# A change to a kernel

A Trainium2 kernel in raw Bass. Each change is traced through the code before it is run; then its result is given, and at the end why.

## The inputs

From the reference program:

~~~python
kernel_name = 'mk_decoder_postln_d1_seqx_r4_9ef18f'
~~~

The reference program's inputs, by name, type and shape:

~~~text
x: float32 [16, 128, 256]
ctx_1024: float32 [16, 128, 256]
L0_attn_wq_lin: float32 [256, 256]
L0_attn_bq_lin: float32 [256]
L0_attn_wk_lin: float32 [256, 256]
L0_attn_bk_lin: float32 [256]
L0_attn_wv_lin: float32 [256, 256]
L0_attn_bv_lin: float32 [256]
L0_attn_wq_loc: float32 [256, 256]
L0_attn_bq_loc: float32 [256]
L0_attn_wk_loc: float32 [256, 256]
L0_attn_bk_loc: float32 [256]
L0_attn_wv_loc: float32 [256, 256]
L0_attn_bv_loc: float32 [256]
L0_attn_wo: float32 [256, 256]
L0_attn_bo: float32 [256]
L0_attn_wg1: float32 [768, 256]
L0_attn_bg1: float32 [256]
L0_attn_wg2: float32 [256, 256]
L0_attn_bg2: float32 [256]
L0_attn_rel_bias: float32 [129, 16]
L0_attn_ln_g: float32 [256]
L0_attn_ln_b: float32 [256]
L0_xattn_Wq: float32 [256, 256]
L0_xattn_Wk: float32 [256, 256]
L0_xattn_Wv: float32 [256, 256]
L0_xattn_Wo: float32 [256, 256]
L0_ffn_router_weight: float32 [32, 256]
L0_ffn_router_bias: float32 [32]
L0_ffn_gate_w: float32 [32, 128, 256]
L0_ffn_up_w: float32 [32, 128, 256]
L0_ffn_down_w: float32 [32, 256, 128]
L0_ffn_shared_gate_w: float32 [256, 256]
L0_ffn_shared_up_w: float32 [256, 256]
L0_ffn_shared_down_w: float32 [256, 256]
~~~

## The kernel

This version passes the check below. Parts that the changes do not touch are left out, as marked.

~~~python
from contextlib import ExitStack
import concourse.bass as bass
import numpy as np
from concourse import mybir
F32 = mybir.dt.float32
F16 = mybir.dt.float16
ALU = mybir.AluOpType
ACT = mybir.ActivationFunctionType
AX_X = mybir.AxisListType.X
U32 = mybir.dt.uint32
P = 128
D = 256
# ... lines 13 to 20 left out
NE = 32
# ... lines 22 to 24 left out
EI = 128
EW = 6 * EI
ROUTE_SCALE = 2.5
NT = NB * TOPK + NE
CAP = NB * P + P
# ... lines 30 to 35 left out
QK_SCALE = float(HD) ** -0.5
# ... lines 37 to 50 left out
W_PIECES = [(0, c, WCHUNK) for c in range(0, W1COLS, WCHUNK)] + [(1, c, 228) for c in range(0, W2COLS, 228)]
# ... lines 52 to 77 left out
def decoder_kernel(nc, x, ctx_t, wcat, vecs, rowvecs, rel_bias, consts, masks, experts, rbias_d, out):
    es = ExitStack()
    with es:
# ... lines 81 to 86 left out
        banks = [es.enter_context(nc.psum_tensor(f"bank{i}", [P, 512], F32)) for i in range(8)]
# ... lines 88 to 111 left out
        with ExitStack() as st:
# ... lines 113 to 172 left out
            def pieces_at(i, table):
                return table.get(i, ())
# ... lines 175 to 208 left out
            with nc.Block() as block:
                @block.sync
                def _(sp):
# ... lines 212 to 219 left out
                    for c, (t, col, width) in enumerate(W_PIECES):
                        wait_split(sp, c - WB)
                        sp.dma_start(wst[:, c % WB, :, 0:width], w_tiles[:, :, t * W1COLS + col:t * W1COLS + col + width]).then_inc(w_in[c % WB], 16)
# ... lines 223 to 228 left out
                def _(pool):
# ... lines 230 to 240 left out
                    def low_part(c):
                        t, col, width = W_PIECES[c]
                        pool.wait_ge(w_hi_done, c + 1)
                        cs = slice(col, col + width)
                        pool.tensor_tensor(w_parts[1][t][:, :, cs], wst[:, c % WB, :, 0:width], w_parts[0][t][:, :, cs], ALU.subtract
# ... lines 246 to 266 left out
                    def ma(n):
                        if live(n):
# ... lines 269 to 271 left out
                            pool.tensor_tensor(gt[:, s], gt[:, s], ldif[:, s], ALU.mult).then_inc(mixa, 1)
# ... lines 273 to 323 left out
                    def kmh(n):
                        if live(n):
# ... lines 326 to 328 left out
                            for b in range(2):
                                pool.tensor_scalar(k_hi[:, s, :, b], kfull[:, s, 0], parq[:, b:b + 1], None, ALU.mult).then_inc(khi_r, 1)
                    def kml(n):
                        if live(n):
# ... lines 333 to 335 left out
                            for b in range(2):
                                pool.tensor_scalar(k_lo[:, s, :, b], kfull[:, s, 1], parq[:, b:b + 1], None, ALU.mult).then_inc(klo_r, 1)
# ... lines 338 to 355 left out
                def _(act):
                    def high_part(c):
                        t, col, width = W_PIECES[c]
                        act.wait_ge(w_in[c % WB], 16 * (c // WB + 1))
                        act.activation(w_parts[0][t][:, :, col:col + width], wst[:, c % WB, :, 0:width], ACT.Copy).then_inc(w_hi_done, 1)
# ... lines 361 to 482 left out
                def _(dve):
                    def low_part(c):
                        t, col, width = W_PIECES[c]
                        dve.wait_ge(w_hi_done, c + 1)
                        cs = slice(col, col + width)
                        dve.tensor_tensor(w_parts[1][t][:, :, cs], wst[:, c % WB, :, 0:width], w_parts[0][t][:, :, cs], ALU.subtract
# ... lines 489 to 492 left out
                    dve.tensor_scalar(halfbg2[:], vec[:, V_BG2:V_BG2 + 2], 0.5, None, ALU.mult).then_inc(halfbg_ready, 1)
                    dve.tensor_scalar(parq[:], par[:], QK_SCALE, None, ALU.mult).then_inc(parq_ready, 1)
                    dve.tensor_scalar(bo2[:, 0], rows[:, 3 * D:4 * D], 1.0, None, ALU.mult).then_inc(bo_ready, 1)
# ... lines 496 to 508 left out
                    def xn_(n):
                        if live(n):
# ... lines 511 to 513 left out
                            dve.tensor_scalar(xn[:, s], xs[:, n], mv[:, s, 0:1], rstd[:, s], ALU.subtract, ALU.mult).then_inc(xn_ready, 1)
# ... lines 515 to 578 left out
                    def lw1(n):
                        if live(n):
# ... lines 581 to 583 left out
                            dve.tensor_tensor(lw[:, s, 1].rearrange("p (h d) -> p h d", h=NH), o_heads[:, :, 0:HD],
                                              rsum[:, s].unsqueeze(2).to_broadcast([P, NH, HD]), ALU.mult).then_inc(pv_rd, 1)
                    def lw0(n):
                        if live(n):
# ... lines 588 to 596 left out
                            dve.tensor_scalar(lw[:, s, 0], room["NUM"][:, 0:D], rden[:, s], None, ALU.mult).then_inc(emptied["NUM"], 1)
                    def yt_(n):
                        if live(n):
# ... lines 600 to 602 left out
                            dve.scalar_tensor_tensor(yt[:, s], xs[:, n], 4.0, room["WO"][:, 0:D], ALU.mult, ALU.add).then_inc(emptied["WO"], 1)
# ... lines 604 to 612 left out
                    def x1(n):
                        if live(n):
                            s = n % 2
                            dve.wait_ge(ln2_rstd, n + 1)
                            dve.tensor_scalar(xs[:, n], yt[:, s], mv2[:, s, 0:1], rstd2[:, s], ALU.subtract, ALU.mult).then_inc(x1_ready, 1)
# ... lines 618 to 642 left out
                def _(pe):
# ... lines 644 to 682 left out
                    def token_major(n, u, col, width):
                        if live(n):
# ... lines 685 to 687 left out
                            for hp, w in ((0, w_hi), (0, w_lo), (1, w_hi)):
                                for k in range(KT):
                                    last = pe.matmul(room[u][:, 0:width], hT[:, n, hp, k], w[:, k, col:col + width], start=t == 0, stop=t == 5)
                                    t += 1
                            last.then_inc(filled[u], 1)
                    def feature_major(n, u, col):
                        if live(n):
                            wait_turn(pe, u, n)
                            pe.wait_ge(hTlo_ready, n + 1)
                            for m in range(KT):
                                t = 0
                                for w, hp in ((w_hi, 0), (w_lo, 0), (w_hi, 1)):
                                    for k in range(KT):
                                        last = pe.matmul(room[u][:, m * P:(m + 1) * P], w[:, k, col + m * P:col + (m + 1) * P], hT[:, n, hp, k],
# ... lines 702 to 739 left out
                    def gate1(n):
                        if live(n):
# ... lines 742 to 745 left out
                            pe.wait_ge(lwlo_r, n + 1)
                            for m in range(KT):
                                t = 0
                                for w, hp in ((w_hi, 0), (w_lo, 0), (w_hi, 1)):
                                    for k in range(6):
                                        part = (lwT_hi, lwT_lo)[hp][:, s, k] if k < 4 else hT[:, n, hp, k - 4]
                                        col = C_WG1 + (k // 2) * D + m * P
                                        last = pe.matmul(room["Z1"][:, m * P:(m + 1) * P], w[:, k % 2, col:col + P], part, start=t == 0, stop=t == 17)
                                        t += 1
                            last.then_inc(filled["Z1"], 1)
                    def gate2(n):
                        if live(n):
                            s = n % 2
                            wait_turn(pe, "Z2", n)
                            pe.wait_ge(z1lo_r, n + 1)
                            for m in range(KT):
                                t = 0
                                for w, z in ((w_hi, z1_hi), (w_lo, z1_hi), (w_hi, z1_lo)):
                                    for k in range(KT):
                                        last = pe.matmul(room["Z2"][:, m * P:(m + 1) * P], w[:, k, C_WG2 + m * P:C_WG2 + (m + 1) * P], z[:, s, k],
                                                         start=t == 0, stop=t == 5)
                                        t += 1
                            last.then_inc(filled["Z2"], 1)
                    def out_proj(n):
                        if live(n):
                            s = n % 2
                            wait_turn(pe, "WO", n)
                            pe.wait_ge(mixlo_r, n + 1)
                            for part in range(2):
                                pe.matmul(room["WO"][:, 0:D], share[:], bo2[:, part], start=part == 0, stop=False)
                            t = 0
                            for m_, w in ((mix_hi, w_hi), (mix_hi, w_lo), (mix_lo, w_hi)):
                                for k in range(KT):
                                    last = pe.matmul(room["WO"][:, 0:D], m_[:, s, k], w[:, k, C_WO:C_WO + D], start=False, stop=t == 5)
                                    t += 1
                            last.then_inc(filled["WO"], 1)
                    for i in range(NB + 10):
                        h_T(i)
                        gate2(i - 8)
                        weighted(i - 6, 2)
                        transposed(i - 5, 0)
                        weighted(i - 6, 3)
                        feature_major(i - 4, "PJ3", C_QLIN)
                        transposed(i - 5, 1)
                        gate1(i - 7)
                        scores(i - 4, 0)
                        transposed(i - 5, 2)
                        weighted(i - 5, 0)
                        kv(i - 5)
                        transposed(i - 5, 3)
                        weighted(i - 5, 1)
                        branches_T(i - 6)
                        feature_major(i - 3, "PJ5", C_KLOC)
                        token_major(i - 3, "PJ1", C_KVLIN, 2 * D)
                        numerator(i - 5)
                        out_proj(i - 10)
                        feature_major(i - 2, "PJ4", C_QLOC)
                        scores(i - 4, 2)
                        token_major(i - 3, "PJ2", C_VLOC, D)
        nc.all_engine_barrier()
        nc.clear_and_free_semaphores(stage_sems[lasting:])
        nc.all_engine_barrier()
        c = Shared()
        c.sem, c.banks, c.x_rows, c.y_rows = sem, banks, x_rows, y_rows
        c.xs, c.xT, c.w_hi, c.w_lo = xs, hT, w2_hi, w2_lo
# ... lines 811 to 816 stand in the diff
        c.padrow, c.padded = padrow, padded
        c.scattered = [sem(f"scattered{k}") for k in range(RR)]
        kept = len(stage_sems)
        cross_attention(nc, c, ctx_t, experts, consts, rbias_d, out)
        nc.all_engine_barrier()
        nc.clear_and_free_semaphores(stage_sems[kept:])
        nc.all_engine_barrier()
        expert_layer(nc, c, consts, out)
class Shared:
    pass
def chain(eng, sem, per, n):
    done = [0]
    def link(instruction):
        done[0] += 1
        instruction.then_inc(sem, 1)
        eng.wait_ge(sem, per * n + done[0])
        assert done[0] <= per
    return link
def half(h, p, lag):
    return h + (p - lag) // 2
def cross_attention(nc, c, ctx_t, experts, consts, rbias_d, out):
    sem, banks, xs, w_hi, w_lo, ident, par, neghalf = c.sem, c.banks, c.xs, c.w_hi, c.w_lo, c.ident, c.par, c.neghalf
    ctx_tiles = ctx_t.rearrange("(k p) (b t) -> p k b t", p=P, t=P)
    shared = c
    with ExitStack() as st:
        def s2(name, shape, dt=F32):
            return st.enter_context(nc.sbuf_tensor(name, shape, dt))
        cst = s2("cst", [P, 2, KT, P])
        c_hi = s2("c_hi", [P, 2, KT, P], F16)
        c_lo = s2("c_lo", [P, 2, KT, P], F16)
        x1 = s2("x1", [P, 2, 2, D], F16)
        x1T = s2("x1T", [P, 2, 2, KT, P], F16)
        xq_hi = s2("xq_hi", [P, 2, KT, P], F16)
        xq_lo = s2("xq_lo", [P, 2, KT, P], F16)
        xk_hi = s2("xk_hi", [P, 2, KT, 2, P], F16)
        xk_lo = s2("xk_lo", [P, 2, KT, 2, P], F16)
        xv_hi = s2("xv_hi", [P, 2, NH, HD + 1], F16)
        xv_lo = s2("xv_lo", [P, 2, NH, HD + 1], F16)
        scx = s2("scx", [P, NG, GH, P])
        mnx = s2("mnx", [P, 2, NG, GH])
        pTx_hi = s2("pTx_hi", [P, 2, GH, P], F16)
        pTx_lo = s2("pTx_lo", [P, 2, GH, P], F16)
        rsx = s2("rsx", [P, 2, NH])
        ao = s2("ao", [P, 2, D])
        aox = s2("aox", [P, 2, 2, D], F16)
        aT = s2("aT", [P, 2, 2, KT, P], F16)
        xstats = s2("xstats", [P, 2, 6])
        xmv = s2("xmv", [P, 2, 2])
        xvar = s2("xvar", [P, 2, 1])
        xrstd = s2("xrstd", [P, 2, 1])
        o_bank, shared_banks = banks[4], banks[0:4] + banks[5:8]
        o_heads = o_bank[:, 0:NH * (HD + 1)].rearrange("p (h d) -> p h d", h=NH)
        LAGS = {"TX": 6, "XPV": 3, "S0": 3, "S1": 3, "XT2": 5, "P3": 4, "CN": 7, "LG": 6, "XWO": 5, "S2": 3, "S3": 3, "P1": 3,
                "XT": 0, "P0": 3, "XPK": 2, "P2": 3, "XPQ": 1}
        ORDERS = [["TX", "CN", "P0"],
                  ["S2", "P2"],
                  ["XPV", "LG", "S3"],
                  ["P3", "P1"],
                  ["S1", "XT"],
                  ["XT2", "XWO", "XPQ"],
                  ["S0", "XPK"]]
        room = {u: shared_banks[[u in order for order in ORDERS].index(True)] for u in LAGS}
        sc_bank, pT_bank = [room[f"S{g}"] for g in range(NG)], [room[f"P{g}"] for g in range(NG)]
        x2_ready = sem("x2_ready")
        filled = {u: sem(f"xps_{u}") for u in LAGS}
# ... lines 882 to 891 left out
        east = s2("east", [P, 2, EW])
# ... lines 893 to 937 left out
        with nc.Block() as block:
            @block.sync
            def _(sp):
# ... lines 941 to 965 left out
            def _(pool):
# ... lines 967 to 979 left out
                def we_low(n, k):
                    if live(n):
                        pool.wait_ge(we_hi_done[k], n + 1)
                        pool.tensor_tensor(shared.we_lo[:, n * 2 + k], east[:, k], shared.we_hi[:, n * 2 + k], ALU.subtract).then_inc(we_lo_done[k], 1)
# ... lines 984 to 999 left out
                def scatter(n, k):
                    if live(n):
# ... lines 1002 to 1006 left out
                        pool.indirect_dma_start(shared.x_rows, bass.IndirectOffsetOnAxis(ap=slot_ix[:, n, k:k + 1], axis=0),
# ... lines 1008 to 1021 left out
            def _(act):
# ... lines 1023 to 1038 left out
                def we_high(n, k):
                    if live(n):
                        act.wait_ge(we_in[k], 16 * (n + 1))
                        act.activation(shared.we_hi[:, n * 2 + k], east[:, k], ACT.Copy).then_inc(we_hi_done[k], 1)
# ... lines 1043 to 1119 left out
            def _(dve):
# ... lines 1121 to 1135 left out
                def xk_low(n):
                    if live(n):
                        wait(dve, xsc_ps[NG - 1], n - 1)
                        dve.wait_ge(xkhi_r, 2 * (n + 1))
                        for b in range(2):
                            dve.scalar_tensor_tensor(xk_lo[:, n % 2, :, b], features("XPK"), par[:, b:b + 1], xk_hi[:, n % 2, :, b],
                                                     ALU.mult, ALU.subtract).then_inc(emptied["XPK"], 1)
                def xq_low(n):
                    if live(n):
                        dve.wait_ge(xqhi_r, n + 1)
                        dve.scalar_tensor_tensor(xq_lo[:, n % 2], features("XPQ"), -QK_SCALE, xq_hi[:, n % 2], ALU.mult, ALU.subtract
# ... lines 1147 to 1156 left out
                def ao_(n):
                    if live(n):
                        dve.wait_ge(xpv_rec, n + 1)
                        wait(dve, aolo_r, n - 1)
                        dve.tensor_tensor(ao[:, n % 2].rearrange("p (h d) -> p h d", h=NH), o_heads[:, :, 0:HD],
                                          rsx[:, n % 2].unsqueeze(2).to_broadcast([P, NH, HD]), ALU.mult).then_inc(xpv_rd, 1)
# ... lines 1163 to 1171 left out
                def x2(n):
                    if live(n):
                        s = n % 2
                        dve.wait_ge(xln_rstd, n + 1)
                        dve.tensor_scalar(xs[:, n], room["XWO"][:, 0:D], xmv[:, s, 0:1], xrstd[:, s], ALU.subtract, ALU.mult).then_inc(x2_ready, 1)
# ... lines 1177 to 1194 left out
                def picks(n):
                    if live(n):
# ... lines 1197 to 1201 left out
                        link(dve.tensor_tensor(cand[:, s, 0:NE].rearrange("p (g e) -> p g e", g=NGRP),
                                               sfc[:, s].rearrange("p (g e) -> p g e", g=NGRP),
                                               gmask[:, s].unsqueeze(2).to_broadcast([P, NGRP, EG]), ALU.mult))
# ... lines 1205 to 1213 left out
                def weights(n):
                    if live(n):
                        s = n % 2
                        link = chain(dve, weight_step, WEIGHT_STEPS, n)
                        link(dve.scalar_tensor_tensor(wraw[:, s], cout[:, s, 0:NE], TAKEN, score[:, s], ALU.is_equal, ALU.mult,
# ... lines 1219 to 1221 left out
                        link(dve.tensor_scalar(wt[:, s], wraw[:, s], winv[:, s], ROUTE_SCALE, ALU.mult, ALU.mult))
                def places(n):
                    if live(n):
# ... lines 1225 to 1229 left out
                        link(dve.tensor_tensor(ykey[:, s], slots[:, s], selc[:, s], ALU.mult))
# ... lines 1231 to 1239 left out
                def payload(n):
                    if live(n):
# ... lines 1242 to 1245 left out
                        link(dve.tensor_tensor(wpick[:, s], wpick[:, s], wt[:, s].unsqueeze(1).to_broadcast([P, TOPK, NE]), ALU.mult))
# ... lines 1247 to 1272 left out
            def _(pe):
# ... lines 1274 to 1278 left out
                def products(u, lhs, rhs, tiles, width, first=True):
                    for m in range(tiles):
                        t = 0
                        for x_, y_ in ((0, 0), (0, 1), (1, 0)):
                            for k in range(KT):
                                last = pe.matmul(room[u][:, m * width:(m + 1) * width], lhs(x_, k, m), rhs(y_, k, m),
# ... lines 1285 to 1287 left out
                def flip(u, source):
                    for part in range(2):
                        for k in range(KT):
                            last = pe.transpose(flipped(u)[:, part, k], source[:, part, k * P:(k + 1) * P], shared.ident16[:])
# ... lines 1292 to 1332 left out
                            last = pe.transpose(pT_bank[g][:, j * P:(j + 1) * P], scx[:, g, j], ident[:])
                        last.then_inc(xpT_ps[g], 1)
                def weighted(n, g):
                    if live(n):
                        s = n % 2
                        pe.wait_ge(xpT_rd[g], n + 1)
                        if g == 0:
                            pe.wait_ge(emptied["XPV"], n + 1)
                            wait(pe, xpv_rd, n)
                        for j, h in enumerate(group_heads(g)):
                            for k, (pp, vv) in enumerate(((pTx_hi, xv_hi), (pTx_hi, xv_lo), (pTx_lo, xv_hi))):
                                last = pe.matmul(o_bank[:, h * (HD + 1):(h + 1) * (HD + 1)], pp[:, g % 2, j], vv[:, s, h],
                                                 start=k == 0, stop=k == 2)
                        last.then_inc(xpv_ps, 1)
                def ao_T(n):
                    if live(n):
                        wait_turn(pe, "XT2", n)
                        pe.wait_ge(aolo_r, n + 1)
                        flip("XT2", aox[:, n % 2])
                def out_proj(n):
                    if live(n):
                        wait_turn(pe, "XWO", n)
                        pe.wait_ge(emptied["XT2"], n + 1)
                        pe.matmul(room["XWO"][:, 0:D], ident[:], xs[:, n], start=True, stop=False)
                        products("XWO", lambda s, k, m: aT[:, n % 2, s, k], lambda s, k, m: W[s][:, k, C_XO:C_XO + D], 1, D, first=False)
                def x2_T(n):
                    if live(n):
                        wait_turn(pe, "TX", n)
                        pe.wait_ge(xhl_lo, n + 1)
                        flip("TX", xhl[:, n % 4])
                def logits(n):
                    if live(n):
                        wait_turn(pe, "LG", n)
                        pe.wait_ge(emptied["TX"], n + 1)
                        t = 0
                        for x_, y_ in ((0, 0), (0, 1), (1, 0)):
                            for k in range(KT):
                                last = pe.matmul(room["LG"][:, 0:NE], shared.xT[:, n, x_, k], W[y_][:, k, C_RT:C_RT + NE], start=t == 0, stop=t == 5)
                                t += 1
                        last.then_inc(filled["LG"], 1)
                def counts(n):
                    if live(n):
                        wait_turn(pe, "CN", n)
                        pe.wait_ge(mask_step, MASK_STEPS * (n + 1))
                        pe.matmul(room["CN"][:, 0:NE], shared.tri[:], selc[:, n % 2], start=True, stop=True)
                        pe.matmul(room["CN"][:, NE:2 * NE], shared.ones[:], selc[:, n % 2], start=True, stop=True).then_inc(filled["CN"], 1)
                for i in range(NB + 7):
                    x2_T(i - 6)
                    v_proj(i - 3)
                    scores(i - 3, 0)
                    ao_T(i - 5)
                    weighted(i - 4, 1)
                    transposed(i - 4, 3)
                    counts(i - 7)
                    logits(i - 6)
                    out_proj(i - 5)
                    scores(i - 3, 2)
                    weighted(i - 4, 2)
                    weighted(i - 4, 3)
                    transposed(i - 3, 1)
                    x1_T(i)
                    transposed(i - 3, 0)
                    k_proj(i - 2)
                    transposed(i - 3, 2)
                    q_proj(i - 1)
# ... lines 1398 to 1406 stand in the diff
    U = 4
    G = 16
    YO = 6
    REGS = 16
    LAG3 = 6
    YS = 4
    with ExitStack() as st:
        def s3(name, shape, dt=F32):
            return st.enter_context(nc.sbuf_tensor(name, shape, dt))
        known = s3("known", [P, 1 + NE])
        place = known[:, 0:1]
        thr = s3("thr", [P, NB - 1])
        over = s3("over", [P, NE, NB - 1])
        PADC = NE // 2
        cnt = s3("cnt", [P, NE])
        ntile = s3("ntile", [P, NE])
        cums = s3("cums", [P, 2, PADC + NE])
        after = s3("after", [P, NE])
        taken = s3("taken", [P, NE])
        used = s3("used", [P, 1])
        block = s3("block", [P, 1])
        owner = s3("owner", [P, 1])
        diag = s3("diag", [P, 2, P])
        tile_e = s3("tile_e", [P, P], U32)
        tile_row = s3("tile_row", [P, P], U32)
        fill_row = s3("fill_row", [P, NE], U32)
        xg = s3("xg", [P, G, RW], U32)
        yo = s3("yo", [P, YO, D])
        with ExitStack() as before_tail:
            def s3t(name, shape, dt=F32):
                return before_tail.enter_context(nc.sbuf_tensor(name, shape, dt))
            sgate = s3t("sgate", [P, 2, KT, CW])
            shid = s3t("shid", [P, 2, KT, CW])
            sh_hi = s3t("sh_hi", [P, 2, KT, CW], F16)
            sh_lo = s3t("sh_lo", [P, 2, KT, CW], F16)
            gT = s3t("gT", [P, U, 2, KT, P], F16)
            eg = s3t("eg", [P, U, EI])
            eh = s3t("eh", [P, U, EI])
            eh_hi = s3t("eh_hi", [P, U, EI], F16)
            eh_lo = s3t("eh_lo", [P, U, EI], F16)
        yg = s3("yg", [P, YS, TOPK * D])
        ypair = s3("ypair", [P, 2, 2 * D])
        yquad = s3("yquad", [P, 2, D])
        ysum = s3("ysum", [P, 4, D])
        fin = s3("fin", [P, 4, D])
        fstats = s3("fstats", [P, 2, 6])
        fmv = s3("fmv", [P, 4, 2])
        fvar = s3("fvar", [P, 2, 1])
        frstd = s3("frstd", [P, 2, 1])
        k_in = sem("k_in")
        pads = sem("pads")
        fill_r, filled = sem("fill_r"), sem("filled")
        tab_step, tab_ps, tab_ready = sem("tab_step"), sem("tab_ps"), sem("tab_ready")
        sg_ps, su_ps, sd_ps = sem("sg_ps"), sem("su_ps"), sem("sd_ps")
        sg_r, shid_r, shhi_r, shlo_r, sacc_r = sem("sg_r"), sem("shid_r"), sem("shhi_r"), sem("shlo_r"), sem("sacc_r")
        gathered = [sem(f"gathered{k}") for k in range(G)]
        gt_ps, gt_r = sem("gt_ps"), sem("gt_r")
        gu_ps, eg_r, eh_r, ehhi_r, ehlo_r = sem("gu_ps"), sem("eg_r"), sem("eh_r"), sem("ehhi_r"), sem("ehlo_r")
        dn_ps, yo_r = sem("dn_ps"), sem("yo_r")
        stored = [sem(f"stored{k}") for k in range(YO)]
        y_in = [sem(f"y_in{k}") for k in range(YS)]
        pair_r, quad_r, ysum_r = sem("pair_r"), sem("quad_r"), sem("ysum_r")
        f_stat, f_mv, f_var, f_rstd, fin_r = sem("f_stat"), sem("f_mv"), sem("f_var"), sem("f_rstd"), sem("fin_r")
        sent = [sem(f"sent{k}") for k in range(4)]
        G_BANK, U_BANK, D_BANK = banks[0:2], banks[2:4], banks[4:6]
        TAB_BANK = banks[6]
# ... lines 1473 to 1476 left out
        with nc.Block() as block_:
            @block_.sync
            def _(sp):
                sp.dma_start(known[:], consts[:, 2 * P + NE:2 * P + 2 * NE + 1]).then_inc(k_in, 16)
                sp.wait_ge(fill_r, 1)
                for half_ in range(2):
                    _, rows = nc.values_load_multi_w_load_instructions(
                        fill_row[0:1, half_ * NE // 2:(half_ + 1) * NE // 2], engines=[mybir.EngineType.SP], min_val=0, max_val=NE * CAP - P,
                        skip_runtime_bounds_check_because="an expert's rows start at a multiple of CAP and are at most CAP - P")
                    for v in rows:
                        sp.dma_start(c.x_rows[bass.ds(v, P), :], c.padrow[:]).then_inc(filled, 16)
# ... lines 1488 to 1492 left out
                for n in range(NT):
                    if n == NE:
                        sp.wait_ge(tab_ready, 2)
                    if n >= NE and n % G == 0:
                        _, rows = nc.values_load_multi_w_load_instructions(
                            tile_row[0:1, n - NE:n - NE + G], engines=[mybir.EngineType.SP], min_val=0, max_val=NE * CAP,
                            skip_runtime_bounds_check_because="the table's rows are at most NE * CAP")
# ... lines 1500 to 1502 left out
                    sp.dma_start(xg[:, n % G], c.x_rows[bass.ds(rows[n % G] if n >= NE else rows[n], P), :]).then_inc(gathered[n % G], 16)
# ... lines 1504 to 1512 left out
            def _(pool):
                pool.memset(cums[:, :, 0:PADC], 0.0).then_inc(pads, 1)
                for n in range(NT):
                    pool.wait_ge(yo_r, n + 1)
                    pool.indirect_dma_start(c.y_rows, bass.IndirectOffsetOnAxis(ap=xg_word(U32, n % G, 0), axis=0),
# ... lines 1518 to 1523 left out
                        pool.tensor_tensor(ypair[:, n % 2], yg[:, n % YS, 0:2 * D], yg[:, n % YS, 2 * D:4 * D], ALU.add).then_inc(pair_r, 1)
                    n = i - 2
                    if live(n):
                        pool.wait_ge(f_var, n + 1)
                        wait(pool, fin_r, n - 1)
                        pool.tensor_tensor(frstd[:, n % 2], fvar[:, n % 2], neghalf[:], ALU.pow).then_inc(f_rstd, 1)
                unrolled(2, final)
            @block_.scalar
            def _(act):
                def shared_chunk(i, p, h):
                    n = i
                    if live(n, NCH):
                        act.wait_ge(sg_ps, n + 1)
                        wait(act, shid_r, n - 1)
                        act.activation(sgate[:, p], G_BANK[p][:].rearrange("p (m t) -> p m t", m=KT), ACT.Silu).then_inc(sg_r, 1)
                        act.wait_ge(shid_r, n + 1)
                        wait(act, sd_ps, n - 1)
                        act.activation(sh_hi[:, p], shid[:, p], ACT.Copy).then_inc(shhi_r, 1)
                unrolled(0, shared_chunk, NCH)
                def tile(i, s, h):
                    n = i - 4
                    if live(n, NT):
                        act.wait_ge(eh_r, n + 1)
                        wait(act, dn_ps, n - U + 1)
                        act.activation(eh_hi[:, n % U], eh[:, n % U], ACT.Copy).then_inc(ehhi_r, 1)
                    n = i - 3
                    if live(n, NT):
                        act.wait_ge(gu_ps, n + 1)
                        wait(act, eh_r, n - U + 1)
                        act.activation(eg[:, n % U], GU_BANK[n % U][:, 0:EI], ACT.Silu).then_inc(eg_r, 1)
                    n = i
                    if live(n, NT):
                        act.wait_ge(gt_ps, n + 1)
                        wait(act, gu_ps, n - U + 1)
                        act.activation(gT[:, n % U], GT_BANK[n % 2], ACT.Copy).then_inc(gt_r, 1)
                unrolled(LAG3, tile, NT)
                for n in range(NB):
                    act.wait_ge(fin_r, n + 1)
                    act.dma_start(out[n], fin[:, n % 4]).then_inc(sent[n % 4], 16)
            @block_.vector
            def _(dve):
                dve.tensor_scalar(fill_row[:], c.count[:], -1.0, None, ALU.add).then_inc(fill_r, 1)
                link = chain(dve, tab_step, TAB_STEPS, 0)
                link(dve.tensor_tensor(cnt[:], c.count[:], c.first[:], ALU.subtract))
                dve.wait_ge(k_in, 16)
                dve.wait_ge(pads, 1)
                link(dve.tensor_scalar(thr[:], known[:, 2:1 + NB], float(P), None, ALU.mult))
                link(dve.tensor_tensor(over[:], cnt[:].unsqueeze(2).to_broadcast([P, NE, NB - 1]),
                                       thr[:].unsqueeze(1).to_broadcast([P, NE, NB - 1]), ALU.is_gt))
                link(dve.tensor_reduce(ntile[:], over[:], AX_X, ALU.add))
                a, b = 0, 1
                link(dve.tensor_copy(cums[:, a, PADC:], ntile[:]))
                reach = 1
                while reach < NE:
                    link(dve.tensor_tensor(cums[:, b, PADC:], cums[:, a, PADC:], cums[:, a, PADC - reach:PADC + NE - reach], ALU.add))
                    a, b = b, a
                    reach *= 2
                link(dve.tensor_scalar(after[:], cums[:, a, PADC:], place, None, ALU.is_le))
                link(dve.tensor_reduce(owner[:], after[:], AX_X, ALU.add))
                link(dve.scalar_tensor_tensor(taken[:], after[:], 1.0, ntile[:], ALU.mult, ALU.mult, accum_out=used[:]))
                link(dve.scalar_tensor_tensor(block[:], owner[:], float(BLOCKS), place, ALU.mult, ALU.add))
                link(dve.tensor_tensor(block[:], block[:], used[:], ALU.subtract))
                link(dve.tensor_scalar(block[:], block[:], 1.0, float(NE * BLOCKS), ALU.add, ALU.min))
                link(dve.tensor_scalar(owner[:], owner[:], float(NE - 1), None, ALU.min))
                link(dve.tensor_scalar(diag[:, 0], ident[:], owner[:], None, ALU.mult))
                link(dve.tensor_scalar(diag[:, 1], ident[:], block[:], None, ALU.mult))
                dve.wait_ge(tab_ps, 1)
                dve.tensor_scalar(tile_row[:], TAB_BANK[:, P:2 * P], float(P), None, ALU.mult).then_inc(tab_ready, 1)
                dve.tensor_scalar(tile_e[:], TAB_BANK[:, 0:P], float(EW), None, ALU.mult).then_inc(tab_ready, 1)
                def shared_chunk(i, p, h):
                    n = i
                    if live(n, NCH):
                        dve.wait_ge(sg_r, n + 1)
                        dve.wait_ge(su_ps, n + 1)
                        wait(dve, shlo_r, n - 1)
                        dve.tensor_tensor(shid[:, p], U_BANK[p][:].rearrange("p (m t) -> p m t", m=KT), sgate[:, p], ALU.mult
                                          ).then_inc(shid_r, 1)
                        dve.wait_ge(shhi_r, n + 1)
                        wait(dve, sd_ps, n - 1)
                        dve.tensor_tensor(sh_lo[:, p], shid[:, p], sh_hi[:, p], ALU.subtract).then_inc(shlo_r, 1)
                    n, q = i - 1, 1 - p
                    if live(n, NCH):
                        dve.wait_ge(sd_ps, n + 1)
                        some = slice(n * CT, n * CT + CT)
                        dve.tensor_tensor(xs[:, some], D_BANK[q][:].rearrange("p (a d) -> p a d", a=CT), xs[:, some], ALU.add
                                          ).then_inc(sacc_r, 1)
                unrolled(1, shared_chunk, NCH)
                def tile(i, s, h):
                    n = i - 4
                    if live(n, NT):
                        dve.wait_ge(ehhi_r, n + 1)
                        dve.tensor_tensor(eh_lo[:, n % U], eh[:, n % U], eh_hi[:, n % U], ALU.subtract).then_inc(ehlo_r, 1)
                    n = i - 3
                    if live(n, NT):
                        dve.wait_ge(eg_r, n + 1)
                        wait(dve, ehlo_r, n - U + 1)
                        dve.tensor_tensor(eh[:, n % U], GU_BANK[n % U][:, EI:2 * EI], eg[:, n % U], ALU.mult).then_inc(eh_r, 1)
                    n = i - 6
                    if live(n, NT):
                        dve.wait_ge(dn_ps, n + 1)
                        wait(dve, stored[n % YO], 16 * (n // YO))
                        dve.tensor_scalar(yo[:, n % YO], DN_BANK[n % 2][:, 0:D], xg_word(F32, n % G, 1), None, ALU.mult).then_inc(yo_r, 1)
                unrolled(LAG3, tile, NT)
                def final(i, p, h):
                    n = i
                    if live(n):
                        dve.wait_ge(pair_r, n + 1)
                        wait(dve, ysum_r, n - 1)
                        dve.tensor_tensor(yquad[:, n % 2], ypair[:, n % 2, 0:D], ypair[:, n % 2, D:2 * D], ALU.add).then_inc(quad_r, 1)
                        dve.wait_ge(quad_r, n + 1)
                        wait(dve, fin_r, n - 3)
                        dve.tensor_tensor(ysum[:, n % 4], yquad[:, n % 2], xs[:, n], ALU.add).then_inc(ysum_r, 1)
                        dve.wait_ge(ysum_r, n + 1)
                        wait(dve, f_mv, n - 1)
                        dve.bn_stats(fstats[:, p], ysum[:, n % 4]).then_inc(f_stat, 1)
                        dve.wait_ge(f_stat, n + 1)
                        dve.bn_aggr(fmv[:, n % 4], fstats[:, p]).then_inc(f_mv, 1)
                        dve.wait_ge(f_mv, n + 1)
                        wait(dve, f_rstd, n - 1)
                        dve.tensor_scalar(fvar[:, p], fmv[:, n % 4, 1:2], LN_EPS, None, ALU.add).then_inc(f_var, 1)
                    n = i - 3
                    if live(n):
                        dve.wait_ge(f_rstd, n + 1)
                        wait(dve, sent[n % 4], 16 * (n // 4))
                        dve.tensor_scalar(fin[:, n % 4], ysum[:, n % 4], fmv[:, n % 4, 0:1], frstd[:, n % 2], ALU.subtract, ALU.mult
                                          ).then_inc(fin_r, 1)
                unrolled(3, final)
            @block_.tensor
            def _(pe):
                def products(o, lhs, rhs, tiles, width):
                    for m in range(tiles):
                        t = 0
                        for x_, y_ in ((0, 0), (0, 1), (1, 0)):
                            for k in range(KT):
                                done = pe.matmul(o[:, m * width:(m + 1) * width], lhs(x_, k, m), rhs(y_, k, m),
                                                 start=t == 0, stop=t == 5)
                                t += 1
                    return done
                def shared_chunk(i, p, h):
                    n = i
                    if live(n, NCH):
                        for col, bank, done in ((C_SG, G_BANK[p], sg_ps), (C_SU, U_BANK[p], su_ps)):
                            wait(pe, shid_r, n - 1)
                            products(bank, lambda s, k, m: W[s][:, k, col + m * P:col + (m + 1) * P],
                                     lambda s, k, m: c.xT[:, n * CT:(n + 1) * CT, s, k], KT, CW).then_inc(done, 1)
                    n, q = i - 1, 1 - p
                    if live(n, NCH):
                        H = (sh_hi, sh_lo)
                        pe.wait_ge(shlo_r, n + 1)
                        wait(pe, sacc_r, n - 1)
                        products(D_BANK[q], lambda s, k, m: H[s][:, q, k, m * P:(m + 1) * P],
                                 lambda s, k, m: W[s][:, k, C_SD:C_SD + D], CT, D).then_inc(sd_ps, 1)
                    if i == 0:
                        pe.wait_ge(tab_step, TAB_STEPS)
                        pe.matmul(TAB_BANK[:, 0:2 * P], c.ones[:], diag[:].rearrange("p s t -> p (s t)"), start=True, stop=True).then_inc(tab_ps, 1)
                unrolled(1, shared_chunk, NCH)
                pe.wait_ge(sacc_r, NCH)
                owners = [e * EW for e in range(NE)]
                def tile(i, s, h):
                    n = i - 2
                    if live(n, NT):
                        if n == NE:
                            pe.wait_ge(tab_ready, 2)
                        if n >= NE and n % REGS == 0:
                            _, values = nc.values_load_multi_w_load_instructions(
                                tile_e[0:1, n - NE:n - NE + REGS], engines=[mybir.EngineType.PE], min_val=0, max_val=(NE - 1) * EW,
                                skip_runtime_bounds_check_because="the table's values are at most (NE - 1) * EW")
                            owners.extend(values)
                        e = owners[n]
                        pe.wait_ge(gt_r, n + 1)
                        wait(pe, eh_r, n - U + 1)
                        products(GU_BANK[n % U], lambda s_, k, m: weight_part(s_, (m * KT + k) * EI, EI, e), lambda s_, k, m: gT[:, n % U, s_, k], 2, P).then_inc(gu_ps, 1)
                    n = i
                    if live(n, NT):
                        pe.wait_ge(gathered[n % G], 16 * (n // G + 1))
                        wait(pe, gt_r, n - 1)
                        for part in range(2):
                            for k in range(KT):
                                done = pe.transpose(GT_BANK[n % 2][:, part, k], xg[:].bitcast(F16)[:, n % G, (part * KT + k) * P:(part * KT + k + 1) * P],
                                                    c.ident16[:])
                        done.then_inc(gt_ps, 1)
                    n = i - 5
                    if live(n, NT):
                        e = owners[n]
                        H = (eh_hi, eh_lo)
                        pe.wait_ge(ehlo_r, n + 1)
                        wait(pe, yo_r, n - 1)
                        for t, (x_, y_) in enumerate(((0, 0), (0, 1), (1, 0))):
                            done = pe.matmul(DN_BANK[n % 2][:, 0:D], H[x_][:, n % U], weight_part(y_, 4 * EI, 2 * EI, e),
                                             start=t == 0, stop=t == 2)
                        done.then_inc(dn_ps, 1)
                unrolled(LAG3, tile, NT)
def kernel(**inp):
    import concourse.bacc as bacc
    from concourse.bass_utils import run_bass_kernel_spmd
    a = {k: np.asarray(v) for k, v in inp.items()}
    arrays = host_arrays(a)
    nc = bacc.Bacc("TRN2", target_bir_lowering=False, num_devices=1)
    aps = {n: nc.dram_tensor(f"in_{n}", v.shape, mybir.dt.from_np(v.dtype), kind="ExternalInput").ap() for n, v in arrays.items()}
    out = nc.dram_tensor("out", (NB, P, D), F32, kind="ExternalOutput").ap()
    decoder_kernel(nc, out=out, **aps)
    r = run_bass_kernel_spmd(nc, [{f"in_{n}": v for n, v in arrays.items()}], core_ids=[0])
    return r.results[0]["out"]
def host_arrays(a):
    L, X, F = "L0_attn_", "L0_xattn_", "L0_ffn_"
    wg1 = a[L + "wg1"]
    wcat = np.concatenate(
        [a[L + "wk_lin"], a[L + "wv_lin"], a[L + "wv_loc"], a[L + "wq_lin"], a[L + "wq_loc"], a[L + "wk_loc"],
         wg1[0:D], wg1[D:2 * D], wg1[2 * D:], a[L + "wg2"], a[L + "wo"],
         a[X + "Wq"].T, a[X + "Wk"].T, a[X + "Wv"].T, a[X + "Wo"].T,
         a[F + "shared_gate_w"].T, a[F + "shared_up_w"].T, a[F + "shared_down_w"].T, a[F + "router_weight"].T], axis=1)
    vecs = np.concatenate([a[L + n].reshape(KT, P).T for n in ("ln_g", "ln_b", "bq_lin", "bq_loc", "bk_loc", "bg1", "bg2")], axis=1)
    rowvecs = np.concatenate([a[L + n] for n in ("bk_lin", "bv_lin", "bv_loc", "bo")])
    relpad = np.full((NH, 2 * P - 1), NEG, np.float32)
    relpad[:, P - 1 - HALF:P + HALF] = a[L + "rel_bias"][64 - HALF:64 + HALF + 1].T
    apart = np.arange(P)[None] - np.arange(P)[:, None] + P - 1
    rel = np.stack([relpad[h][apart] for g in range(NG) for h in group_heads(g)], axis=1).reshape(P, NH * P)
    masks = (np.arange(P)[:, None] // HD % 2 == np.arange(2)[None]).astype(np.float32)
    place = np.arange(P, dtype=np.float32)
    eye, earlier = np.eye(P, dtype=np.float32), (place[:, None] < place[None]).astype(np.float32)
    first_row = np.arange(NE, dtype=np.float32) * CAP
    dest = ((np.arange(NB)[None, :, None] * P + np.arange(P)[:, None, None]) * TOPK + np.arange(TOPK)).reshape(P, NB * TOPK)
    consts = np.concatenate([eye, earlier, np.tile(first_row + 1, (P, 1)), place[:, None],
                             np.tile(np.arange(NE, dtype=np.float32), (P, 1)), dest], axis=1).astype(np.float32)
    gate, up = (a[F + n].transpose(2, 0, 1).reshape(KT, P, NE, EI).transpose(1, 2, 0, 3).reshape(P, NE, KT * EI) for n in ("gate_w", "up_w"))
    down = a[F + "down_w"].transpose(2, 0, 1)
    experts = np.concatenate([gate, up, down], axis=2)
    ctx_t = a["ctx_1024"].reshape(NB * P, D).T
    return {n: np.ascontiguousarray(v) for n, v in dict(
        x=a["x"], ctx_t=ctx_t, wcat=wcat, vecs=vecs, rowvecs=rowvecs, rel_bias=rel, consts=consts, masks=masks, experts=experts, rbias_d=a[F + "router_bias"]).items()}
~~~

## The check

Each version is built for the chip and then run in the instruction-level simulator with its race detector on. The run must end, and the outputs must be finite and agree with the reference within bounds. A version can fail by a data race, a semaphore race, a deadlock, NaN or inf, wrong values, a read of memory that it has not written, or a refusal by the build. The simulator fills memory that was never written with NaN and refuses most reads of bytes that still belong to an earlier tile. The race detector takes semaphore waits and drains, with what follows from them, as order. Queue order serves between TensorE's matmuls and transposes, except in the row-tile case below; on another engine it does not order a compute instruction's write after an earlier compute instruction's read, whatever the distance. It also counts as data races, when nothing orders them, two engines on one PSUM bank and 32-partition quadrant, reads included; two matmuls from different row tiles of one tiling mode into one bank and quadrant; and two Pool instructions in which different Q7 cores both read or both write the same 16 partitions, the cores being counted from each operand's start partition. A wait on an engine's compute instruction covers its earlier compute instructions. Most reads of SBUF or PSUM bytes last written under another tensor's name are refused, padding included.

## Change 1, to the kernel above

~~~diff
--- before.py
+++ after.py
@@ -811,6 +811,7 @@
         c.ident, c.par, c.neghalf = ident, par, neghalf
         c.tri, c.rbias = sb("tri", [P, P]), sb("rbias", [P, NE])
         c.ones = sb("ones", [P, P])
+        c.weights_at = nc._sbuf_addr_for_side(None)
         c.we_hi, c.we_lo = sb("we_hi", [P, NE, EW], F16), sb("we_lo", [P, NE, EW], F16)
         c.first, c.count = sb("first", [P, NE]), sb("count", [P, NE])
         c.ident16 = sb("ident16", [P, P], F16)
@@ -1398,9 +1399,13 @@
                     weighted(i - 3, 0)
 def expert_layer(nc, c, consts, out):
     sem, banks, xs, W, ident, neghalf = c.sem, c.banks, c.xs, (c.w_hi, c.w_lo), c.ident, c.neghalf
-    E = [part[:].rearrange("p e w -> p (e w)") for part in (c.we_hi, c.we_lo)]
+    views = {}
+    for part in range(2):
+        for col, width in [(k * EI, EI) for k in range(4)] + [(4 * EI, 2 * EI)]:
+            views[part, col] = nc.alloc_sbuf_tensor_at(f"we{part}_{col}", [P, (NE - 1) * EW + width], F16,
+                                                       offset=c.weights_at + 2 * (part * NE * EW + col), align_bytes=2)
     def weight_part(part, col, width, of_expert):
-        return E[part][:, col:col + (NE - 1) * EW + width][:, bass.ds(of_expert, width)]
+        return views[part, col][:, bass.ds(of_expert, width)]
     CT = 2
     NCH = NB // CT
     CW = CT * P
~~~

### Trace

1. Hunks in order.
 - Hunk 1 adds `c.weights_at = nc._sbuf_addr_for_side(None)` just before `c.we_hi, c.we_lo = sb(...)`. It records an SBUF address and adds no instruction.
 - Hunk 2a removes `E`, the flat views of `c.we_hi` and `c.we_lo`, and builds ten tensors with `nc.alloc_sbuf_tensor_at`, named `we{part}_{col}`, at `c.weights_at + 2 * (part * NE * EW + col)`.
 - Hunk 2b makes `weight_part` return a dynamic slice of one of those tensors. No semaphore, PSUM bank or loop changes. The readers are the PE matmuls into `GU_BANK` and `DN_BANK`.

2. Are all keys present? `gu` calls `weight_part(s_, (m * KT + k) * EI, EI, e)` with m in 0..1. KT = D/P = 2, so k is in 0..1 and the columns are 0, 128, 256, 384. `dn` calls `weight_part(y_, 4 * EI, 2 * EI, e)`, column 512. The comprehension makes 0, 128, 256, 384 with width 128 and 512 with width 256, for parts 0 and 1. Every lookup resolves, and the ten names are distinct.

3. Do the slices stay inside? EW = 6 * 128 = 768 and (NE - 1) * EW = 31 * 768 = 23808. A width-128 view holds 23936 elements. At the last expert, e = 23808, the slice is 23808..23936, exactly the end. For column 512 the view has 24064 elements and ends at 512 + 24064 = 24576 = NE * EW of its part. At e = 0 the slice is 0..width; at e = 16 * 768 = 12288 column 128 reads 12416..12544 of the part, the old formula's place. Bounds close on the width `(NE - 1) * EW + width`.

4. Do the addresses meet the old tensors? `we_hi` takes 32 * 768 * 2 = 49152 bytes per partition and `we_lo` the same. Part 1 starts at `weights_at + 49152`. If the recorded address is where the next `sb` lands, the views overlay `we_hi` and `we_lo` byte for byte. 49152 is a multiple of 128, so padding between the two is not expected. The definition of `sb` (lines 81 to 86) is left out, so that match is likely rather than proved. Offsets are even, and the Trainium skill's SBUF page asks only for element alignment, 2 bytes for F16; `align_bytes=2` agrees. PE may read SBUF, so the operands are legal.

5. Could the extra tensors exhaust space? Counted as fresh space, ten views of about 47 KB would far exceed SBUF. The call fixes the offset, which points to an overlay; what its allocator does on overlap is not printed, and stays a small chance of a refusal at build.

6. Who writes the bytes, and under which name? In `cross_attention`, `act.activation(shared.we_hi[:, n * 2 + k], east[:, k], ACT.Copy)` writes the hi part and `pool.tensor_tensor(shared.we_lo[:, n * 2 + k], ...)` the lo part. For n = 0 this fills experts 0 and 1; for the last n, with 16 blocks covering 32 experts, 30 and 31. All these writes carry the tensors `we_hi` and `we_lo`. No printed line writes `we0_0` or any other view, and the change adds no writer.

7. Are the writes ordered with the reads? `nc.all_engine_barrier()` stands on both sides of the semaphore clear between `cross_attention` and `expert_layer`. Timing is therefore closed, and no race follows from the overlay.

8. Which read comes first? In `tile`, i = 2 gives n = 0, `e = owners[0]` = 0. After `gt_r` >= 1, `products(GU_BANK[0], ...)` begins with x_ = 0, k = 0, m = 0: `weight_part(0, 0, 128, 0)` = `views[0, 0][:, bass.ds(0, 128)]`. Those bytes were last written as `we_hi`, and the read names `we0_0`. The check refuses most reads of bytes last written under another tensor's name. The barrier orders the accesses but does not rename the bytes. If step 4's address did not match, the views would fall on bytes under yet another name or on unwritten ones, which meets the same rule.

9. Remaining places: the `dn` matmul at i = 5 reads `views[0, 512]`, with the same mismatch. Middle tiles such as n = 40, with a register `e`, and the last tile do the same. The views overlap each other, but none is written, so no clobber arises among them.

10. Weighing: indices, widths, alignment and ordering hold, and on hardware the values would likely be right. The name mismatch is certain on every schedule at the first expert matmul, ahead of any output. A build refusal of the overlay is only possible. The forecast is a refused read in the expert layer's first gate product.

Verdict before the run: it reads memory that it has not written, or goes out of bounds (chance of passing: 10 in 100).

### Result

The version read memory that it had not written, or went out of bounds.

~~~text
RuntimeError: Attempt to read data for sbuf tensor we0_0_14432 (id: 127) accessed memory that's potentially conflicting with
  - we_hi (line 82, 
~~~

## Trying a fix

Step 8 found it: `we0_0_14432` (id 127) is `views[0, 0]`, and `we_hi` is the name under which ACT wrote. The message is cut after "line 82,". If the matmuls keep reading the views, the repair must write both parts through the views, and make Pool read the high part there.

~~~diff
--- before.py
+++ after.py
@@ -814,4 +814,10 @@
         c.weights_at = nc._sbuf_addr_for_side(None)
         c.we_hi, c.we_lo = sb("we_hi", [P, NE, EW], F16), sb("we_lo", [P, NE, EW], F16)
+        c.weight_cols = [(k * EI, EI) for k in range(4)] + [(4 * EI, 2 * EI)]
+        c.weight_views = {}
+        for part in range(2):
+            for col, width in c.weight_cols:
+                c.weight_views[part, col] = nc.alloc_sbuf_tensor_at(f"we{part}_{col}", [P, (NE - 1) * EW + width], F16,
+                                                                    offset=c.weights_at + 2 * (part * NE * EW + col), align_bytes=2)
         c.first, c.count = sb("first", [P, NE]), sb("count", [P, NE])
         c.ident16 = sb("ident16", [P, P], F16)
@@ -982,5 +988,9 @@
                     if live(n):
                         pool.wait_ge(we_hi_done[k], n + 1)
-                        pool.tensor_tensor(shared.we_lo[:, n * 2 + k], east[:, k], shared.we_hi[:, n * 2 + k], ALU.subtract).then_inc(we_lo_done[k], 1)
+                        e = (n * 2 + k) * EW
+                        for col, width in shared.weight_cols:
+                            last = pool.tensor_tensor(shared.weight_views[1, col][:, e:e + width], east[:, k, col:col + width],
+                                                      shared.weight_views[0, col][:, e:e + width], ALU.subtract)
+                        last.then_inc(we_lo_done[k], 1)
                 def ao_low(n):
                     if live(n):
@@ -1041,5 +1051,8 @@
                     if live(n):
                         act.wait_ge(we_in[k], 16 * (n + 1))
-                        act.activation(shared.we_hi[:, n * 2 + k], east[:, k], ACT.Copy).then_inc(we_hi_done[k], 1)
+                        e = (n * 2 + k) * EW
+                        for col, width in shared.weight_cols:
+                            last = act.activation(shared.weight_views[0, col][:, e:e + width], east[:, k, col:col + width], ACT.Copy)
+                        last.then_inc(we_hi_done[k], 1)
                 def xk_high(n):
                     if live(n):
@@ -1400,9 +1413,5 @@
 def expert_layer(nc, c, consts, out):
     sem, banks, xs, W, ident, neghalf = c.sem, c.banks, c.xs, (c.w_hi, c.w_lo), c.ident, c.neghalf
-    views = {}
-    for part in range(2):
-        for col, width in [(k * EI, EI) for k in range(4)] + [(4 * EI, 2 * EI)]:
-            views[part, col] = nc.alloc_sbuf_tensor_at(f"we{part}_{col}", [P, (NE - 1) * EW + width], F16,
-                                                       offset=c.weights_at + 2 * (part * NE * EW + col), align_bytes=2)
+    views = c.weight_views
     def weight_part(part, col, width, of_expert):
         return views[part, col][:, bass.ds(of_expert, width)]
~~~

Each expert's 768 columns are now written as four pieces of 128 and one of 256, each under the name that later reads it. Only the fifth instruction increments, and a wait on it covers the earlier four, so counts stay. `we_hi` and `we_lo` still reserve the space. The risks are the earlier overlay allocation, a left-out reader of `we_hi`, and a check coarser than bytes on the overlapping views; none is likely, so passing is favoured. Chance of passing: 77 in 100.

The patched version passed the check.

The pass confirms that writing through the views satisfies the naming rule, without a simulated clobber; the patched version was not run on a chip. If the overlay is exact, the same values go to the same addresses in the same order, so the patch only quiets the check and removes no hardware fault. The column views stay, but each half's one instruction per part becomes five. The `we_lo` hunk was not tested alone.

## Why change 1 failed

The stated check decides: most reads of bytes last written under another tensor's name are refused, and the message shows it applied. Before the change, `E` was a view of `c.we_hi` and `c.we_lo`, the tensors that ACT and Pool wrote, so writer and reader shared a name.

On a chip a name does not exist. If the overlay is exact, the bytes are right, and the `nc.all_engine_barrier()` calls order write before read, so likely only the checker objects (not run).

The trace in hindsight. The forecast was right; steps 6 and 8 decided it. Recounted: 31 * 768 = 23808; 23808 + 128 = 23936; 512 + 24064 = 24576; 32 * 768 * 2 = 49152; all stand. Step 4 rested on the left-out `sb`, and step 5 on the unseen allocator. The first result settles that the build accepted the overlay and that `we0_0` meets bytes of `we_hi`. An exact match of every view with `we_hi` or `we_lo` remains unproved: the patched version writes and reads through the views, so its pass shows only that no conflict with other tensors came to light.

To carry over. When a change makes a new tensor at the address of an existing one, check under which name the bytes were last written: this check refuses most such reads under another name, even if address, bounds and order are all right.
